# Second-layer attention: the per-query negated maximum reaches its bias row by DMA alone, without the TensorE transpose through PSUM bank 7

A Trainium2 kernel in raw Bass, reviewed for correctness before it was run.

## The reference

~~~python
import numpy as np
import jax
import jax.numpy as jnp
def _softmax(x, axis=-1):
    return jax.nn.softmax(x, axis=axis)
def _gelu(x):
    return jax.nn.gelu(x, approximate=True)
def _silu(x):
    return jax.nn.silu(x)
def _sigmoid(x):
    return jax.nn.sigmoid(x)
def _layernorm(x, axis=-1, eps=1e-05):
    m = jnp.mean(x, axis=axis, keepdims=True)
    v = jnp.var(x, axis=axis, keepdims=True)
    return (x - m) / jnp.sqrt(v + eps)
def _scatter_add(tgt, idx, src, axis=0):
    return tgt.at[idx].add(src)
def _segment_sum(src, seg, n):
    return jax.ops.segment_sum(src, seg, n)
kernel_name = 'mk_flamingo_gated_d2_seqx_r8_10b4d6'
def setup_inputs(seed: int=0):
    np.random.seed(seed)
    _w = jnp.asarray
    def _rec_inputs():
        import jax
        import jax.numpy as jnp
        _rk = jax.random.key(seed)
        x = 7.22e-05 + 1 * jax.random.normal(jax.random.fold_in(_rk, 1), (4, 256, 256), jnp.float32)
        _lenS = 256 - jax.random.randint(jax.random.fold_in(_rk, 7), (4,), 0, max(1, 256 // 4) + 1, jnp.int32)
        _lenS2 = 1601 - jax.random.randint(jax.random.fold_in(_rk, 8), (4,), 0, max(1, 1601 // 4) + 1, jnp.int32)
        _ctx_1024P = jax.random.normal(jax.random.fold_in(_rk, 11), (4, 16, 128), jnp.float32)
        _ctx_1024c = jax.random.dirichlet(jax.random.fold_in(_rk, 511), 0.3 * jnp.ones((16,), jnp.float32), (4, 1601))
        _ctx_1024t = jnp.einsum('bsk,bkd->bsd', _ctx_1024c, _ctx_1024P)
        _ctx_1024t = _ctx_1024t * jax.lax.rsqrt(jnp.mean(jnp.square(_ctx_1024t)) + 1e-12) * 0.953939
        ctx_1024 = -0.000673644 + 1.00013 * (_ctx_1024t + 0.3 * jax.random.normal(jax.random.fold_in(_rk, 611), (4, 1601, 128), jnp.float32))
        _validS = jnp.arange(256)[None, :] < _lenS[:, None]
        _validS2 = jnp.arange(1601)[None, :] < _lenS2[:, None]
        _causal = jnp.tril(jnp.ones((256, 256), dtype=bool))
        mask_BxS2_bf1 = jnp.ones((4, 1601), dtype=bool)
        _g = jax.random.normal(jax.random.fold_in(_rk, 9001), (2, 2), jnp.float32)
        _g = jnp.sign(_g) * jnp.maximum(jnp.abs(_g), 1.0) + (_g == 0) * 1.0
        g_xattn = _g[0]
        g_ffn = _g[1]
        return (x, ctx_1024, mask_BxS2_bf1, g_xattn, g_ffn)
    x, ctx_1024, mask_BxS2_bf1, g_xattn, g_ffn = _rec_inputs()
    def _L0_xattn_setup():
        import jax, jax.numpy as jnp
        import numpy as np
        B, S1, S2, DCA = (2, 256, 128, 16)
        QDIM, KDIM, H = (256, 128, 16)
        HD = QDIM // H
        SCALE = HD ** (-0.5)
        EPS = 1e-06
        DCA_WEIGHT = 1.0
        def _ln(t, w, b):
            m = jnp.mean(t, axis=-1, keepdims=True)
            v = jnp.var(t, axis=-1, keepdims=True)
            return (t - m) * jax.lax.rsqrt(v + EPS) * w + b
        def _attn(q, k, v):
            s = jnp.einsum('bhqd,bhkd->bhqk', q, k) * SCALE
            p = jax.nn.softmax(s, axis=-1)
            return jnp.einsum('bhqk,bhkd->bhqd', p, v)
        key = jax.random.key(seed)
        ks = jax.random.split(key, 8)
        w = lambda k, shape: jax.random.normal(k, shape, jnp.float32) * 0.02
        return {'x': jax.random.normal(ks[0], (B, S1, QDIM), jnp.float32), 'y': jax.random.normal(ks[1], (B, S2 + DCA, KDIM), jnp.float32), 'Wq': w(ks[2], (QDIM, QDIM)), 'bq': jnp.zeros((QDIM,), jnp.float32), 'Wk': w(ks[3], (KDIM, QDIM)), 'bk': jnp.zeros((QDIM,), jnp.float32), 'Wv': w(ks[4], (KDIM, QDIM)), 'bv': jnp.zeros((QDIM,), jnp.float32), 'Wkv_dca': w(ks[5], (KDIM, 2 * QDIM)), 'bkv_dca': jnp.zeros((2 * QDIM,), jnp.float32), 'qn_w': jnp.ones((HD,), jnp.float32), 'qn_b': jnp.zeros((HD,), jnp.float32), 'kn_w': jnp.ones((HD,), jnp.float32), 'kn_b': jnp.zeros((HD,), jnp.float32), 'kn_dca_w': jnp.ones((HD,), jnp.float32), 'kn_dca_b': jnp.zeros((HD,), jnp.float32), 'Wo': w(ks[6], (QDIM, QDIM)), 'bo': jnp.zeros((QDIM,), jnp.float32)}
    _L0_xattn_all = _L0_xattn_setup()
    _L0_xattn_in = {k: v for k, v in _L0_xattn_all.items() if k in ('Wq', 'bq', 'Wk', 'bk', 'Wv', 'bv', 'Wkv_dca', 'bkv_dca', 'qn_w', 'qn_b', 'kn_w', 'kn_b', 'kn_dca_w', 'kn_dca_b', 'Wo', 'bo')}
    del _L0_xattn_all
    def _L0_ffn_setup():
        import jax, jax.numpy as jnp
        import numpy as np
        B, S, EMB = (4, 256, 256)
        LAT, HID = (64, 128)
        E, K = (16, 8)
        SCALE = 2.5
        def _w(key, shape, fan_in):
            return jax.random.normal(key, shape, jnp.float32) * fan_in ** (-0.5)
        def _sqrelu(x):
            return jnp.square(jax.nn.relu(x))
        key = jax.random.key(seed)
        ks = jax.random.split(key, 11)
        return {'x': jax.random.normal(ks[0], (B, S, EMB), jnp.float32), 'sw1': _w(ks[1], (HID, EMB), EMB), 'swg': _w(ks[2], (HID, EMB), EMB), 'sw2': _w(ks[3], (EMB, HID), HID), 'rw1': _w(ks[4], (E, HID, LAT), LAT), 'rwg': _w(ks[5], (E, HID, LAT), LAT), 'rw2': _w(ks[6], (E, LAT, HID), HID), 'Wg': _w(ks[7], (E, EMB), EMB), 'Wdown': _w(ks[8], (LAT, EMB), EMB), 'Wup': _w(ks[9], (EMB, LAT), LAT), 'biases': jnp.zeros((E,), jnp.float32)}
    _L0_ffn_all = _L0_ffn_setup()
    _L0_ffn_in = {k: v for k, v in _L0_ffn_all.items() if k in ('sw1', 'swg', 'sw2', 'rw1', 'rwg', 'rw2', 'Wg', 'Wdown', 'Wup', 'biases')}
    del _L0_ffn_all
    def _L1_xattn_setup():
        import jax, jax.numpy as jnp
        import numpy as np
        N_HEADS = 16
        N_KV_HEADS = 8
        HEAD_DIM = 128
        D_TEXT = 256
        D_VISION = 128
        GROUPS = N_HEADS // N_KV_HEADS
        key = jax.random.key(seed)
        ks = jax.random.split(key, 6)
        B, T_text, T_vis = (4, 256, 72)
        text_hidden = jax.random.normal(ks[0], (B, T_text, D_TEXT), dtype=jnp.float32)
        vision_tokens = jax.random.normal(ks[1], (B, T_vis, D_VISION), dtype=jnp.float32)
        vision_mask = jnp.ones((B, T_vis), dtype=bool)
        s = 0.02
        Wq = jax.random.normal(ks[2], (D_TEXT, N_HEADS * HEAD_DIM), dtype=jnp.float32) * s
        Wk = jax.random.normal(ks[3], (D_VISION, N_KV_HEADS * HEAD_DIM), dtype=jnp.float32) * s
        Wv = jax.random.normal(ks[4], (D_VISION, N_KV_HEADS * HEAD_DIM), dtype=jnp.float32) * s
        Wo = jax.random.normal(ks[5], (N_HEADS * HEAD_DIM, D_TEXT), dtype=jnp.float32) * s
        return {'text_hidden': text_hidden, 'vision_tokens': vision_tokens, 'vision_mask': vision_mask, 'Wq': Wq, 'Wk': Wk, 'Wv': Wv, 'Wo': Wo}
    _L1_xattn_all = _L1_xattn_setup()
    _L1_xattn_in = {k: v for k, v in _L1_xattn_all.items() if k in ('Wq', 'Wk', 'Wv', 'Wo')}
    del _L1_xattn_all
    def _L1_ffn_setup():
        import jax, jax.numpy as jnp
        import numpy as np
        D_MODEL = 256
        D_EXPERT = 1024
        EPS = 1e-08
        def ternary_quant(w):
            scale = jnp.mean(jnp.abs(w)) + EPS
            q = jnp.clip(jnp.round(w / scale), -1.0, 1.0) * scale
            return w + jax.lax.stop_gradient(q - w)
        key = jax.random.key(seed)
        k_x, k_up, k_gate, k_down = jax.random.split(key, 4)
        std_in = 1.0 / np.sqrt(D_MODEL)
        std_exp = 1.0 / np.sqrt(D_EXPERT)
        return {'x': jax.random.normal(k_x, (4, 256, D_MODEL), dtype=jnp.float32), 'W_up': jax.random.normal(k_up, (D_EXPERT, D_MODEL), dtype=jnp.float32) * std_in, 'W_gate': jax.random.normal(k_gate, (D_EXPERT, D_MODEL), dtype=jnp.float32) * std_in, 'W_down': jax.random.normal(k_down, (D_MODEL, D_EXPERT), dtype=jnp.float32) * std_exp}
    _L1_ffn_all = _L1_ffn_setup()
    _L1_ffn_in = {k: v for k, v in _L1_ffn_all.items() if k in ('W_up', 'W_gate', 'W_down')}
    del _L1_ffn_all
    return {'x': x, 'ctx_1024': ctx_1024, 'mask_BxS2_bf1': mask_BxS2_bf1, 'g_xattn': g_xattn, 'g_ffn': g_ffn, 'L0_xattn_Wq': _L0_xattn_in['Wq'], 'L0_xattn_bq': _L0_xattn_in['bq'], 'L0_xattn_Wk': _L0_xattn_in['Wk'], 'L0_xattn_bk': _L0_xattn_in['bk'], 'L0_xattn_Wv': _L0_xattn_in['Wv'], 'L0_xattn_bv': _L0_xattn_in['bv'], 'L0_xattn_Wkv_dca': _L0_xattn_in['Wkv_dca'], 'L0_xattn_bkv_dca': _L0_xattn_in['bkv_dca'], 'L0_xattn_qn_w': _L0_xattn_in['qn_w'], 'L0_xattn_qn_b': _L0_xattn_in['qn_b'], 'L0_xattn_kn_w': _L0_xattn_in['kn_w'], 'L0_xattn_kn_b': _L0_xattn_in['kn_b'], 'L0_xattn_kn_dca_w': _L0_xattn_in['kn_dca_w'], 'L0_xattn_kn_dca_b': _L0_xattn_in['kn_dca_b'], 'L0_xattn_Wo': _L0_xattn_in['Wo'], 'L0_xattn_bo': _L0_xattn_in['bo'], 'L0_ffn_sw1': _L0_ffn_in['sw1'], 'L0_ffn_swg': _L0_ffn_in['swg'], 'L0_ffn_sw2': _L0_ffn_in['sw2'], 'L0_ffn_rw1': _L0_ffn_in['rw1'], 'L0_ffn_rwg': _L0_ffn_in['rwg'], 'L0_ffn_rw2': _L0_ffn_in['rw2'], 'L0_ffn_Wg': _L0_ffn_in['Wg'], 'L0_ffn_Wdown': _L0_ffn_in['Wdown'], 'L0_ffn_Wup': _L0_ffn_in['Wup'], 'L0_ffn_biases': _L0_ffn_in['biases'], 'L1_xattn_Wq': _L1_xattn_in['Wq'], 'L1_xattn_Wk': _L1_xattn_in['Wk'], 'L1_xattn_Wv': _L1_xattn_in['Wv'], 'L1_xattn_Wo': _L1_xattn_in['Wo'], 'L1_ffn_W_up': _L1_ffn_in['W_up'], 'L1_ffn_W_gate': _L1_ffn_in['W_gate'], 'L1_ffn_W_down': _L1_ffn_in['W_down']}
def reference(x, ctx_1024, mask_BxS2_bf1, g_xattn, g_ffn, L0_xattn_Wq, L0_xattn_bq, L0_xattn_Wk, L0_xattn_bk, L0_xattn_Wv, L0_xattn_bv, L0_xattn_Wkv_dca, L0_xattn_bkv_dca, L0_xattn_qn_w, L0_xattn_qn_b, L0_xattn_kn_w, L0_xattn_kn_b, L0_xattn_kn_dca_w, L0_xattn_kn_dca_b, L0_xattn_Wo, L0_xattn_bo, L0_ffn_sw1, L0_ffn_swg, L0_ffn_sw2, L0_ffn_rw1, L0_ffn_rwg, L0_ffn_rw2, L0_ffn_Wg, L0_ffn_Wdown, L0_ffn_Wup, L0_ffn_biases, L1_xattn_Wq, L1_xattn_Wk, L1_xattn_Wv, L1_xattn_Wo, L1_ffn_W_up, L1_ffn_W_gate, L1_ffn_W_down):
    import jax
    import jax.numpy as jnp
    def _L0_xattn_ref(x, y, Wq, bq, Wk, bk, Wv, bv, Wkv_dca, bkv_dca, qn_w, qn_b, kn_w, kn_b, kn_dca_w, kn_dca_b, Wo, bo):
        import jax, jax.numpy as jnp
        import numpy as np
        B, S1, S2, DCA = (2, 256, 128, 16)
        QDIM, KDIM, H = (256, 128, 16)
        HD = QDIM // H
        SCALE = HD ** (-0.5)
        EPS = 1e-06
        DCA_WEIGHT = 1.0
        def _ln(t, w, b):
            m = jnp.mean(t, axis=-1, keepdims=True)
            v = jnp.var(t, axis=-1, keepdims=True)
            return (t - m) * jax.lax.rsqrt(v + EPS) * w + b
        def _attn(q, k, v):
            s = jnp.einsum('bhqd,bhkd->bhqk', q, k) * SCALE
            p = jax.nn.softmax(s, axis=-1)
            return jnp.einsum('bhqk,bhkd->bhqd', p, v)
        b, s1, _ = x.shape
        y_dca = y[:, -DCA:, :]
        y_main = y[:, :-DCA, :]
        kv_dca = (y_dca @ Wkv_dca + bkv_dca).reshape(b, DCA, 2, H, HD)
        k_dca = _ln(kv_dca[:, :, 0], kn_dca_w, kn_dca_b)
        v_dca = kv_dca[:, :, 1]
        s2 = y_main.shape[1]
        q = _ln((x @ Wq + bq).reshape(b, s1, H, HD), qn_w, qn_b)
        kv = jnp.concatenate([y_main @ Wk + bk, y_main @ Wv + bv], axis=-1)
        kv = kv.reshape(b, s2, H, 2 * HD)
        k = _ln(kv[..., :HD], kn_w, kn_b)
        v = kv[..., HD:]
        qT = q.transpose(0, 2, 1, 3)
        ctx = _attn(qT, k.transpose(0, 2, 1, 3), v.transpose(0, 2, 1, 3))
        ctx = ctx.transpose(0, 2, 1, 3).reshape(b, s1, QDIM)
        ctx_dca = _attn(qT, k_dca.transpose(0, 2, 1, 3), v_dca.transpose(0, 2, 1, 3))
        ctx_dca = ctx_dca.transpose(0, 2, 1, 3).reshape(b, s1, QDIM)
        ctx = ctx + DCA_WEIGHT * ctx_dca
        return ctx @ Wo + bo
    def _L0_ffn_ref(x, sw1, swg, sw2, rw1, rwg, rw2, Wg, Wdown, Wup, biases):
        import jax, jax.numpy as jnp
        import numpy as np
        B, S, EMB = (4, 256, 256)
        LAT, HID = (64, 128)
        E, K = (16, 8)
        SCALE = 2.5
        def _w(key, shape, fan_in):
            return jax.random.normal(key, shape, jnp.float32) * fan_in ** (-0.5)
        def _sqrelu(x):
            return jnp.square(jax.nn.relu(x))
        b, s, d = x.shape
        x2 = x.reshape(-1, d)
        shared = x2 @ sw1.T * _sqrelu(x2 @ swg.T) @ sw2.T
        xl = x2 @ Wdown.T
        probas = jax.nn.sigmoid(x2 @ Wg.T)
        _, idx = jax.lax.top_k(probas + biases, K)
        p = jnp.take_along_axis(probas, idx, axis=-1)
        p = p / p.sum(-1, keepdims=True) * SCALE
        T = x2.shape[0]
        w_dense = jnp.zeros((T, E), x2.dtype).at[jnp.arange(T)[:, None], idx].add(p)
        acc = jnp.zeros_like(xl)
        for e in range(E):
            ye = xl @ rw1[e].T * _sqrelu(xl @ rwg[e].T) @ rw2[e].T
            acc = acc + w_dense[:, e:e + 1] * ye
        out = shared + acc @ Wup.T
        return out.reshape(b, s, d)
    def _L1_xattn_ref(text_hidden, vision_tokens, vision_mask, Wq, Wk, Wv, Wo):
        import jax, jax.numpy as jnp
        import numpy as np
        N_HEADS = 16
        N_KV_HEADS = 8
        HEAD_DIM = 128
        D_TEXT = 256
        D_VISION = 128
        GROUPS = N_HEADS // N_KV_HEADS
        B, T_text, _ = text_hidden.shape
        T_vis = vision_tokens.shape[1]
        scale = jnp.float32(np.sqrt(HEAD_DIM))
        q = (text_hidden @ Wq).reshape(B, T_text, N_HEADS, HEAD_DIM).transpose(0, 2, 1, 3)
        k = (vision_tokens @ Wk).reshape(B, T_vis, N_KV_HEADS, HEAD_DIM).transpose(0, 2, 1, 3)
        v = (vision_tokens @ Wv).reshape(B, T_vis, N_KV_HEADS, HEAD_DIM).transpose(0, 2, 1, 3)
        k = jnp.repeat(k, GROUPS, axis=1)
        v = jnp.repeat(v, GROUPS, axis=1)
        scores = jnp.einsum('bhtd,bhsd->bhts', q, k) / scale
        mask = vision_mask[:, None, None, :]
        scores = jnp.where(mask, scores, -jnp.inf)
        attn = jax.nn.softmax(scores, axis=-1)
        attn = jnp.nan_to_num(attn, nan=0.0)
        out = jnp.einsum('bhts,bhsd->bhtd', attn, v)
        out = out.transpose(0, 2, 1, 3).reshape(B, T_text, N_HEADS * HEAD_DIM)
        return out @ Wo
    def _L1_ffn_ref(x, W_up, W_gate, W_down):
        import jax, jax.numpy as jnp
        import numpy as np
        D_MODEL = 256
        D_EXPERT = 1024
        EPS = 1e-08
        def ternary_quant(w):
            scale = jnp.mean(jnp.abs(w)) + EPS
            q = jnp.clip(jnp.round(w / scale), -1.0, 1.0) * scale
            return w + jax.lax.stop_gradient(q - w)
        wu = ternary_quant(W_up)
        wg = ternary_quant(W_gate)
        wd = ternary_quant(W_down)
        up = jnp.einsum('bsd,ed->bse', x, wu)
        gate = jnp.einsum('bsd,ed->bse', x, wg)
        hidden = jax.nn.silu(up) * gate
        return jnp.einsum('bse,de->bsd', hidden, wd)
    x = x + jnp.tanh(g_xattn[0]) * _L0_xattn_ref(_layernorm(x, axis=-1), ctx_1024, L0_xattn_Wq, L0_xattn_bq, L0_xattn_Wk, L0_xattn_bk, L0_xattn_Wv, L0_xattn_bv, L0_xattn_Wkv_dca, L0_xattn_bkv_dca, L0_xattn_qn_w, L0_xattn_qn_b, L0_xattn_kn_w, L0_xattn_kn_b, L0_xattn_kn_dca_w, L0_xattn_kn_dca_b, L0_xattn_Wo, L0_xattn_bo)
    x = x + jnp.tanh(g_ffn[0]) * _L0_ffn_ref(_layernorm(x, axis=-1), L0_ffn_sw1, L0_ffn_swg, L0_ffn_sw2, L0_ffn_rw1, L0_ffn_rwg, L0_ffn_rw2, L0_ffn_Wg, L0_ffn_Wdown, L0_ffn_Wup, L0_ffn_biases)
    x = x + jnp.tanh(g_xattn[1]) * _L1_xattn_ref(_layernorm(x, axis=-1), ctx_1024, mask_BxS2_bf1, L1_xattn_Wq, L1_xattn_Wk, L1_xattn_Wv, L1_xattn_Wo)
    x = x + jnp.tanh(g_ffn[1]) * _L1_ffn_ref(_layernorm(x, axis=-1), L1_ffn_W_up, L1_ffn_W_gate, L1_ffn_W_down)
    return x
_drawn_inputs = setup_inputs
def setup_inputs(seed=0):
    import zlib
    import numpy as np
    out = dict(_drawn_inputs(seed))
    spreads = {'g_ffn': (-1.0, 0.6),
     'L0_xattn_bq': (0.0, 0.344),
     'L0_xattn_bk': (0.0, 0.1),
     'L0_xattn_bv': (0.0, 0.1),
     'L0_xattn_bkv_dca': (0.0, 0.1),
     'L0_xattn_qn_w': (1.0, 0.6),
     'L0_xattn_qn_b': (0.0, 0.362),
     'L0_xattn_kn_w': (1.0, 0.6),
     'L0_xattn_kn_b': (0.0, 0.8),
     'L0_xattn_kn_dca_w': (1.0, 0.6),
     'L0_xattn_kn_dca_b': (0.0, 0.8),
     'L0_xattn_bo': (0.0, 0.1),
     'L0_ffn_biases': (0.0, 0.1)}
    factors = {'L1_xattn_Wq': 8.0, 'L1_xattn_Wk': 8.0}
    for name, (base, spread) in spreads.items():
        noise = np.random.default_rng([zlib.crc32(name.encode()), seed]).standard_normal(out[name].shape)
        drawn = base * np.exp(spread * noise) if base else spread * noise
        out[name] = jnp.asarray(drawn.astype(out[name].dtype))
    for name, factor in factors.items():
        out[name] = (out[name] * factor).astype(out[name].dtype)
    return out
~~~

## The kernel before

This version passed the check below.

Parts that the change does not touch are left out, as marked.

~~~python
from contextlib import ExitStack
import concourse.bass as bass
from concourse import mybir
F32 = mybir.dt.float32
BF16 = mybir.dt.bfloat16
U8 = mybir.dt.uint8
I32 = mybir.dt.int32
ALU = mybir.AluOpType
ACT = mybir.ActivationFunctionType
AX = mybir.AxisListType
B, S, D, KD = 4, 256, 256, 128
S2, NDCA = 1601, 16
NMAIN = S2 - NDCA
NKT = 13
TAIL = S2 - 12 * 128
TMAIN = NMAIN - 12 * 128
H = 16
NT = B * S // 128
E = 16
NG = B * 8
SCALE1 = 1.0 / float(128.0 ** 0.5)
NEG = 1e30
HALF = 801
INS = ["x", "ctxT", "ctxk", "mrow", "mcol", "mtail", "gates", "wk0", "wv0", "wo0", "bo0", "prm",
# ... lines 25 to 28 left out
NF = 3
STEPPED = ((1, 0), (1, 1), (1, 2))
# ... lines 31 to 38 left out
class Plan:
    def __init__(self):
# ... lines 41 to 46 left out
        self.stage3()
    def fill(self, bank, *piece):
        self.slot[piece] = (bank, self.fills[bank])
        self.fills[bank] += 1
# ... lines 51 to 344 left out
    def stage1(self):
        to = self.main
        def piece(*p, bank=None):
            if bank is not None:
                self.fill(bank, *p)
            to.append(p)
        def fold():
            for h in range(H):
# ... lines 353 to 389 left out
        for s in range(2 * E + 2):
            if s < 2 * E:
                for k in (1, 0, 2):
                    self.fill(3 * (s % 2) + k, "up", s, k)
                piece("up", s)
            next(ends, None)
# ... lines 396 to 420 left out
    def qproj(self, g, bank=4):
        self.fill(bank, "qp", g)
        self.main.append(("qp", g))
        yield
        yield
        self.main.append(("ql", g))
        yield
    def turn(self, g, first):
        self.turns += g > 0
        return 4 + self.turns % 3 if g else first
    def maxima(self, g):
        for k in range(9):
            if k < 8:
                self.fill(self.turn(g, 4), "md", g, k // 2, k % 2)
                self.main.append(("md", g, k // 2, k % 2))
                yield
            if k:
                self.fill(self.turn(g, 5), "mb", g, (k - 1) // 2, (k - 1) % 2)
                self.main.append(("mb", g, (k - 1) // 2, (k - 1) % 2))
                yield
        self.main.append(("mf", g))
        yield
        yield
        yield
        self.fill(7, "m1n", g)
        self.main.append(("m1n", g))
        yield
        self.rowed.add(g)
        self.main.append(("m1r", g))
        yield
    def stage2(self):
        to = self.main
        rowed = self.rowed
        ntile = [0]
        def piece(*p, bank=None):
            if bank is not None:
                self.fill(bank, *p)
            to.append(p)
        def masked(b):
            assert b < 2 or ("m1n", 8 * (b - 1) - 1) in self.slot
            assert ("m1n", 8 * b) not in self.slot
            for k in range(7):
                piece("mk", b, k)
                yield
        def context(b):
            piece("cxl", b)
            yield
            yield
            for kind in ("cx", "cz", "cy"):
                for half in range(2):
                    piece(kind, b, half)
                    yield
        def values(b):
            piece("vl", b)
            yield
            for q in range(3):
                piece("vc", b, q)
                yield
            yield
        def ternary(*which):
            for i in which:
                piece("twl", i)
# ... lines 483 to 495 left out
        def finish(g):
# ... lines 497 to 499 left out
            if last:
                piece("xh", 0)
                for t in range(2):
                    self.fill(4 + t, "o1p", B - 1, t)
                    piece("o1h", t)
            yield
# ... lines 506 to 528 left out
        for s in range(ns + LAG1 + 1):
            g, kt = s // NKT, s % NKT
            now[0] = s
            while g < NG and g not in rowed:
                next(mgs)
                paced[0] += 1
# ... lines 535 to 598 left out
def program(nc, a, out):
    root = ExitStack()
    with root:
        T, V, A, G, SP = nc.tensor, nc.vector, nc.scalar, nc.gpsimd, nc.sync
# ... lines 603 to 605 left out
        def sem(name):
            return root.enter_context(nc.semaphore(name))
# ... lines 608 to 616 left out
        arena = root.enter_context(nc.sbuf_tensor("arena", [128, 207 * 256], F32))
# ... lines 618 to 639 left out
        BK = [root.enter_context(nc.psum_tensor(f"BK{i}", [128, 512], F32)) for i in range(8)]
# ... lines 641 to 653 left out
        KB = 1024
# ... lines 655 to 675 left out
        Q = sb("Q", [128, 2, 8, 256], BF16, L0b)
# ... lines 677 to 736 left out
        M1h, M1l = (sb(f"M1{i}", [128, 2, H, 128], BF16, Region(p0_at + 8 * KB * i, p0_at + 8 * KB * (i + 1))) for i in range(2))
        CTa, CTb = Region(base, va1_at), Region(va1_at, p0_at)
        ctl = sb("ctl", [128, B, S2], BF16, CTa)
        dch = [sb(f"dch{b}", [128, S2 - 256], BF16, CTa) for b in range(B)]
        cth = sb("cth", [128, B, S2], BF16, CTb)
        MK = Region(kst1_at, q_end - 16 * KB)
        mb8 = sb("mb8", [128, S2], U8, MK)
        mst = sb("mst", [128, 8], F32, MK)
        cmb = sb("cmb", [128, 2, HALF], BF16, MK)
        cmd = sb("cmd", [128, 2, HALF], BF16, MK)
        qh_lo = MK.at
        qh = sb("qh", [128, 3, 512], BF16, MK)
        ql = sb("ql", [128, 3, 512], BF16, MK)
        rl = sb("rl", [128, 3, 512], BF16, MK)
        CK, L1 = Region(81 * KB, kst1_at), Region(q_end)
        SM = Region(p0_at + 16 * KB, 81 * KB)
        ckh = sb("ckh", [128, B, NKT, 128], BF16, CK)
        ckl = sb("ckl", [128, B, NKT, 128], BF16, CK)
        junk = sb("junk", [128, 512], BF16, CTa)
        P1 = [sb(f"P1_{i}", [128, 512], F32, CK) for i in range(NR)]
        mcb = sb("mcb", [128, B, NKT], F32, CK)
        mc8 = sb("mc8", [128, B, 12], U8, CK)
        mt8 = sb("mt8", [128, B], U8, CK)
        mp1 = sb("mp1", [128, 4, 2], F32, CTb)
        mm1 = sb("mm1", [128, 4], F32, CTb)
        onb = sb("onb", [128, 128], BF16, CTb)
        on1 = sb("on1", [128, 128], F32, CTb)
        ones = sb("ones", [128, 128], F32, CTb)
        dn = sb("dn", [128, 8], F32, CTb)
        mng = sb("mng", [4, 2, 128], BF16, CTb)
        Ph = [sb(f"Ph_{i}", [128, 512], BF16, (L1, CTb)[i == 0]) for i in range(NR)]
        Pl = [sb(f"Pl_{i}", [128, 512], BF16, (L1, SM)[i == 0]) for i in range(NR)]
        ckf = sb("ckf", [128, NKT, 128], F32, L1)
        low_ = arena[:, (L1.at - 6656) // 4:(L1.at - 6656) // 4 + 256].bitcast(BF16)
        mrw = sb("mrw", [128, 2, 512], BF16, SM)
        acc = sb("acc", [128, 2, 512], F32, L1)
        rc = sb("rc", [128, 512], F32, L1)
        oN = sb("oN", [128, H, S], F32, L1)
        tw = [sb(f"tw{i}", [128, 2048], BF16, L1) for i in range(3)]
        wr = sb("wr", [128, 2048], F32, L1)
        asum = sb("asum", [128, 3], F32, L1)
        as4 = sb("as4", [128, 4], F32, L1)
        sc = sb("sc", [128, 3], F32, L1)
        hs_ = sb("hs_", [128, 3, 2], F32, L1)
        F1 = Region(base, 107 * KB)
        ctf = [ctf0] + [wr[:, 0:S2]] * 3
        p_at = rwv[:, 0:2048].bitcast(BF16)
        wr_at = wr.bitcast(BF16)
        xh = sb("xh", [128, 2, 2, 512], BF16, F1)
        xlo = sb("xlo", [128, 2, 2, 512], BF16, F1)
        sg = sb("sg", [128, NF, 512], F32, F1)
# ... lines 788 to 796 left out
        rowd = [nc.dram_tensor(f"rowd{i}", (16, 128), BF16, kind="Internal").ap() for i in range(2)]
        rowf = nc.dram_tensor("rowf", (512,), F32, kind="Internal").ap()
# ... lines 799 to 809 left out
        rows = [sem(f"rows{i}") for i in range(2)]
        bounced1 = [sem(f"bounced1{i}") for i in range(2)]
        rows1 = [sem(f"rows1{i}") for i in range(2)]
        stored = sem("stored")
# ... lines 814 to 830 left out
        def scaled(b, r):
            return (scaled_pool, 5 * b - 4 + r) if b else (scaled_dve, r or 5)
        def summed(u):
            return (ss_dve, u + 1) if u < 5 else (ss_pool, u - 4)
# ... lines 835 to 839 left out
        for u in range(11 * B):
            wide = u % 11 not in ((4, 5, 9, 10) if u >= 11 else (3, 4, 9, 10))
            on_pool = wide and (u >= 11 or u % 2 == 1)
            splits.append((on_pool, sum(p == on_pool for p, _ in splits) + 1))
        def split(u):
            on_pool, n = splits[u]
# ... lines 846 to 918 left out
        def pe_norm_turn(turn, b):
            buf = norm_buffer(turn)
            i, n = slot["ln", turn, b]
            pe.wait_ge(ld_id, 16)
            pe.wait_ge(free[i], n)
            pe.wait_ge(norm1, 8 * (turn - 1) + 2 * b + 2) if turn else pe.wait_ge(norm0, 2 * b + 2)
            for k in range(2):
                for c in range(2):
                    j = 2 * c + k
                    t = T.transpose(BK[7][:, 128 * j:128 * j + 128], buf[:, k, 128 * c:128 * c + 128], idn[:, :])
            t.then_inc(full[7], 1)
        mask_done, mk_done, mx_ready = (sem(n) for n in ("mask_done", "mk_done", "mx_ready"))
# ... lines 931 to 933 left out
        def dve_mask(b, k):
# ... lines 935 to 951 left out
            elif k == 4:
# ... lines 953 to 955 left out
                dve.wait_ge(dve_chain.sem, dve_chain.n)
                V.tensor_scalar(mst[:, 6:7], mst[:, 5:6], 1.0, None, ALU.max).then_inc(dve_chain.sem, dve_chain.up())
                dve.wait_ge(dve_chain.sem, dve_chain.n)
                V.reciprocal(mst[:, 7:8], mst[:, 6:7]).then_inc(dve_chain.sem, dve_chain.up())
# ... lines 960 to 968 left out
                if k == 6:
                    t.then_inc(mk_done, 1)
        def pool_mask(b, k):
            if k == 6:
                kept, _ = mask_temp(b)
                pool.wait_ge(mk_done, b + 1)
                if b >= 2:
                    pool.wait_ge(*filled("mb", 8 * (b - 1) - 1, 3, 1))
                for lo, hi in ((0, 401), (401, HALF)):
                    G.tensor_copy(cmb[:, b % 2, lo:hi], kept[:, S2 - HALF + lo:S2 - HALF + hi])
                    t = G.tensor_tensor(cmd[:, b % 2, lo:hi], kept[:, lo:hi], kept[:, S2 - HALF + lo:S2 - HALF + hi],
                                        ALU.subtract)
                t.then_inc(mx_ready, 1)
        rw_split, sel_done, z3_done, wt_zeroed, xl_done, hs_done, pw3_done, r2_done, dn_done, ct_done, ct_high = (
            sem(n) for n in ("rw_split", "sel_done", "z3_done", "wt_zeroed", "xl_done", "hs_done", "pw3_done", "r2_done",
                             "dn_done", "ct_done", "ct_high"))
        ct_step, ct_step_high = sem("ct_step"), sem("ct_step_high")
        ac_done = sem("ac_done")
        mcb_done, q_high, max1_done, p_high, p_low, summed1, pv_done, recip_out, recip_row, ck_high, ck_low, tern_done = (
            sem(n) for n in ("mcb_done", "q_high", "max1_done", "p_high", "p_low", "summed1", "pv_done",
                             "recip_out", "recip_row", "ck_high", "ck_low", "tern_done"))
        l1_set, t_lt, t_half, dn_recip, pv_taken = (sem(n) for n in ("l1_set", "t_lt", "t_half", "dn_recip", "pv_taken"))
        def prep_over(queue):
            queue.wait_ge(*filled("qr", B - 1, 6))
            queue.wait_ge(*emptied("kt", B - 1, 1, 3))
            queue.wait_ge(*split(11 * B - 2))
            queue.wait_ge(*split(11 * B - 1))
            queue.wait_ge(*scaled(B - 1, 4))
            for hf_ in range(2):
                queue.wait_ge(slotted[hf_], 384 * (B - 1))
        def project1(i, t2, lo, hi):
            for h in range(lo, hi):
                t = mm(BK[i][:, 0:256], oN[:, h, 128 * t2:128 * t2 + 128], N1[:, h, :], start=(h == 0), stop=(h == H - 1))
            return t
        def tensor_main():
            for piece in plan.main:
                kind, arg = piece[0], piece[1:]
                i, n = slot.get(piece, (None, None))
                if n is not None:
                    pe.wait_ge(free[i], n)
                if kind == "ln3":
                    pe_norm_turn(*arg)
                elif kind == "kv":
# ... lines 1012 to 1019 left out
                elif kind == "q":
# ... lines 1021 to 1023 left out
                    pe.wait_ge(wk_centred, 2)
                    mm(BK[i][:, 0:256], xnT[:, 0, tok:tok + 128], wk[:, 2, :], stop=False)
                    mm(BK[i][:, 0:256], xnT[:, 1, tok:tok + 128], wk[:, 3, :], start=False).then_inc(full[i], 1)
                elif kind == "qt":
                    b, = arg
                    pe.wait_ge(*scaled(b, 0))
                    for j in range(4):
                        t = T.transpose(BK[i][:, 128 * j:128 * j + 128],
                                        kc[:, 14 + j % 2, 128 * (j // 2):128 * (j // 2) + 128], idn[:, :])
                    t.then_inc(full[i], 1)
                elif kind == "kt":
# ... lines 1035 to 1037 left out
                    if c < 3:
                        for j in range(4):
                            t = T.transpose(BK[i][:, 128 * j:128 * j + 128], kc[:, 4 * c + j, cs], idn[:, :])
                    else:
                        T.transpose(BK[i][:, 0:TAIL], kc[0:TAIL, 12, cs], idn[0:TAIL, 0:TAIL])
                        t = T.transpose(BK[i][:, 128:128 + TAIL], kc[0:TAIL, 13, cs], idn[0:TAIL, 0:TAIL])
                    t.then_inc(full[i], 1)
                elif kind == "bvt":
                    pe.wait_ge(bv_done, 1)
                    for c in range(2):
                        t = T.transpose(BK[i][:, 128 * c:128 * c + 128], wv[:, 2, 128 * c:128 * c + 128], idn[:, :])
                    t.then_inc(full[i], 1)
                elif kind == "bvo":
                    pe.wait_ge(*emptied("bvt"))
                    pe.wait_ge(ld_wo, 16)
                    mm(BK[i][:, 0:256], ocT[:, 0, 0:128], wo[:, 0, :], stop=False)
                    mm(BK[i][:, 0:256], ocT[:, 1, 0:128], wo[:, 1, :], start=False).then_inc(full[i], 1)
                elif kind == "qr":
                    b, p = arg
# ... lines 1057 to 1059 left out
                    for j in range(2):
                        o = BK[i][:, 256 * j:256 * j + 256]
                        mm(o, rsb[:, (p + j) % 4, 2, :], qth[:, w_], stop=False)
                        t = mm(o, rsb[:, (p + j) % 4, 3, :], qtl[:, w_], start=False)
                    t.then_inc(full[i], 1)
                elif kind == "kr":
# ... lines 1066 to 1070 left out
                    pe.wait_ge(rsb_done, 1)
                    mm(BK[i][:, 0:m], rsb[:, p % 4, 0, :], kth[p // 4][:, w_], stop=False)
                    mm(BK[i][:, 0:m], rsb[:, p % 4, 1, :], ktl[p // 4][:, w_], start=False).then_inc(full[i], 1)
                elif kind == "mx":
                    g, u, c = arg
# ... lines 1076 to 1095 left out
                elif kind == "mneg":
                    g, = arg
                    pe.wait_ge(max_done, g + 1)
                    T.transpose(BK[i][0:16, 0:128], mmx[:, g % 2, :], idn[:, :]).then_inc(full[i], 1)
                elif kind == "sc":
                    s, = arg
# ... lines 1102 to 1186 left out
                elif kind == "wt":
# ... lines 1188 to 1190 left out
                    for k in range(4):
                        t = T.transpose(BK[i][0:64, 128 * k:128 * k + 128],
                                        pw3[:, 4 * ch + k, :, :].rearrange("p a e -> p (a e)"), idn[:, :])
                    t.then_inc(full[i], 1)
                elif kind == "up":
# ... lines 1196 to 1198 left out
                    for m in (1, 0):
                        i, n = slot["up", s, m]
                        pe.wait_ge(free[i], n)
                        pe.wait_ge(rw_split, 8)
                        mm(BK[i][:, :], rwh[:, m, 128 * e:128 * e + 128], xl[:, ch, :], stop=False)
                        mm(BK[i][:, :], rwl[:, m, 128 * e:128 * e + 128], xl[:, ch, :], start=False).then_inc(full[i], 1)
                    i, n = slot["up", s, 2]
                    pe.wait_ge(free[i], n)
                    pe.wait_ge(sel_done, 1)
# ... lines 1208 to 1220 left out
                elif kind == "tl":
# ... lines 1222 to 1225 left out
                    pe.wait_ge(ld_moe["sw2"], 16)
                    mm(o, hsh[:, ch, 128 * k:128 * k + 128], w2[:, :], stop=False)
                    pe.wait_ge(ac_done, ch + 1)
                    pe.wait_ge(ld_moe["Wu"], 16)
                    mm(o, xlX[:, 128 * k:128 * k + 128], wu_[:, :], start=False).then_inc(full[i], 1)
                elif kind == "qp":
                    g, = arg
                    b = g // 8
                    pe.wait_ge(*emptied("ln", 2, b))
                    pe.wait_ge(m1_split, H)
                    for j in range(2):
                        for dt in range(2):
                            o, high, xh_ = BK[i][:, 256 * j:256 * j + 256], M1h[:, dt, 2 * (g % 8) + j, :], xq[:, dt, b, 0, :]
                            mm(o, high, xh_, start=(dt == 0), stop=False)
                            mm(o, high, xq[:, dt, b, 1, :], start=False, stop=False)
                            t = mm(o, M1l[:, dt, 2 * (g % 8) + j, :], xh_, start=False, stop=(dt == 1))
                    t.then_inc(full[i], 1)
                elif kind in ("md", "mb"):
                    g, u, hf_ = arg
                    lo, hi = ((0, 512), (512, HALF))[hf_]
                    pe.wait_ge(q_high, g + 1)
                    pe.wait_ge(mx_ready, g // 8 + 1)
                    mm(BK[i][:, 0:hi - lo], qh[:, g % 3, 128 * u:128 * u + 128],
                       (cmd if kind == "md" else cmb)[:, g // 8 % 2, lo:hi]).then_inc(full[i], 1)
                elif kind == "m1n":
                    g, = arg
                    pe.wait_ge(max1_done, g + 1)
                    T.transpose(BK[7][0:4, 0:128], mm1[:, :], idn[:, :]).then_inc(full[7], 1)
                elif kind == "s1":
                    s, = arg
                    g, kt = s // NKT, s % NKT
                    b, r, m = g // 8, g % 3, rows_of(kt)[0]
                    ks = slice(128 * kt, 128 * kt + m)
                    high = cth[:, b, ks] if kt < 2 else dch[b][:, 128 * kt - 256:128 * kt - 256 + m]
                    o = BK[i][0:m, :]
                    pe.wait_ge(*emptied("qp", g))
                    if kt < 2:
                        pe.wait_ge(rows1[g % 2], 16 * (g // 2 + 1))
                        pe.wait_ge(l1_set, 4)
                        mm(o, onb[:, 0:m], mrw[:, g % 2, :], stop=False)
                    mm(o, high, qh[:, r, :], start=False, stop=False)
                    mm(o, high, ql[:, r, :], start=False, stop=False)
                    mm(o, ctl[:, b, ks], qh[:, r, :], start=False).then_inc(full[i], 1)
                elif kind == "v1":
                    s, = arg
                    g, kt = s // NKT, s % NKT
                    b, k, m = g // 8, s % NR, rows_of(kt)[0]
                    j = 2 + g % 2
                    pe.wait_ge(p_low, s + 1)
                    pe.wait_ge(ck_low, 3 * b + 3)
                    if kt == 0:
                        pe.wait_ge(pv_taken, g - 1)
                    mm(BK[j][:, :], ckh[0:m, b, kt, :], Ph[k][0:m, :], start=(kt == 0), stop=False)
                    mm(BK[j][:, :], ckl[0:m, b, kt, :], Ph[k][0:m, :], start=False, stop=False)
                    mm(BK[j][:, :], ckh[0:m, b, kt, :], Pl[k][0:m, :], start=False,
                       stop=(kt == NKT - 1)).then_inc(pv_done, 1)
                elif kind == "o1a":
                    g, = arg
                    pe.wait_ge(summed1, 12 * (g + 1))
                    pe.wait_ge(l1_set, 4)
                    for u in range(4):
                        t = mm(BK[7][:, u:u + 1], acc[:, g % 2, 128 * u:128 * u + 128], ones[:, 0:1])
                    t.then_inc(full[7], 1)
                elif kind == "o1h":
                    t2, = arg
                    i, n = slot["o1p", B - 1, t2]
                    pe.wait_ge(free[i], n)
                    pe.wait_ge(pv_taken, 8 * B - 1)
# ... lines 1294 to 1311 left out
        def vector_main():
# ... lines 1313 to 1322 left out
            for piece in plan.main:
                kind, arg = piece[0], piece[1:]
                i, n = slot.get(piece, (None, None))
                if kind == "ln3" and arg[0] == 2:
                    dve_norm_low(arg[1])
# ... lines 1328 to 1369 left out
                elif kind == "scale":
                    b, r = arg
                    lo, hi, m = ((14, 16, 128), (0, 4, 128), (4, 8, 128), (8, 12, 128), (12, 14, TAIL))[r]
                    if b == 0:
                        dve.wait_ge(ss_root, r or 5)
                        V.reciprocal(ss[0:m, lo:hi, :], ss[0:m, lo:hi, :]).then_inc(ss_recip, 1)
                        v = kc[0:m, lo:hi, :].rearrange("p k (h d) -> p (k h) d", d=16)
                        dve.wait_ge(ss_recip, r or 5)
                        V.tensor_tensor(v, v, ss[0:m, lo:hi, :].rearrange("p k h -> p (k h)").unsqueeze(2)
                                        .to_broadcast([m, (hi - lo) * 16, 16]), ALU.mult).then_inc(scaled_dve, 1)
# ... lines 1380 to 1400 left out
                elif kind == "mx":
                    g, u, c = arg
                    dve.wait_ge(full[i], n + 1)
                    dve.wait_ge(max_done, g - 1)
                    V.tensor_reduce(mxp[:, g % 2, u, c:c + 1], BK[i][:, :], AX.X, ALU.max).then_inc(free[i], 1)
                elif kind == "mt":
                    g, r = arg
# ... lines 1408 to 1411 left out
                    V.tensor_reduce(mmx[:, g % 2, 8 * r + 4:8 * r + 8], mb[:, :, TMAIN:TAIL], AX.X,
                                    ALU.max).then_inc(free[i], 1)
                elif kind == "mm":
                    g, = arg
                    dve.wait_ge(*emptied("mt", g, 0))
                    dve.wait_ge(*emptied("mt", g, 1))
                    V.tensor_reduce(mmx[:, g % 2, :].rearrange("p (r k v) -> p r k v", r=2, k=2)[:, :, 0, :],
                                    mxp[:, g % 2, :, :].rearrange("p (r v) c -> p r v c", r=2), AX.X,
                                    ALU.max).then_inc(max_done, 1)
                elif kind == "mneg":
                    g, = arg
# ... lines 1423 to 1462 left out
                elif kind == "ra":
# ... lines 1464 to 1474 left out
                    for k in range(4 * ch, 4 * ch + 4):
                        V.max(m8[:, k, :], pb[:, k, :]).then_inc(dve_chain.sem, dve_chain.up())
                elif kind == "rb":
                    ch, = arg
# ... lines 1479 to 1525 left out
                elif kind == "up":
                    s, = arg
                    k = s % 2
                    (g1, n1), (g3, n3) = slot["up", s, 0], slot["up", s, 2]
                    dve.wait_ge(r2_done, s + 1)
                    dve.wait_ge(full[g1], n1 + 1)
# ... lines 1532 to 1552 left out
                elif kind == "ql":
                    g, = arg
                    i, n = slot["qp", g]
                    dve.wait_ge(full[i], n + 1)
                    dve.wait_ge(q_high, g + 1)
                    V.tensor_tensor(ql[:, g % 3, :], BK[i][:, :], qh[:, g % 3, :], ALU.subtract).then_inc(free[i], 1)
                elif kind == "mb":
                    g, u, hf_ = arg
                    k, w = 8 * g + 2 * u + hf_, (512, HALF - 512)[hf_]
                    dve.wait_ge(full[i], n + 1)
                    dve.wait_ge(*emptied("md", g, u, hf_))
                    dve.wait_ge(p_used, 208)
                    dve.wait_ge(max1_done, g)
                    if k:
                        dve.wait_ge(*emptied("mb", (k - 1) // 8, (k - 1) % 8 // 2, (k - 1) % 2))
                    V.tensor_tensor_reduce(out=junk[:, 0:w], in0=BK[i][:, 0:w], in1=rl[:, k % 3, 0:w], scale=1.0,
                                           scalar=-3e38, op0=ALU.add, op1=ALU.max,
                                           accum_out=mp1[:, u, hf_:hf_ + 1]).then_inc(free[i], 1)
                elif kind == "mf":
                    g, = arg
                    dve.wait_ge(*emptied("mb", g, 3, 1))
                    V.tensor_reduce(mm1[:, :], mp1[:, :, :], AX.X, ALU.max).then_inc(max1_done, 1)
                elif kind == "m1n":
                    g, = arg
                    dve.wait_ge(full[7], n + 1)
                    dve.wait_ge(bounced1[g % 2], 16 * (g // 2))
                    V.tensor_scalar(mng[:, g % 2, :], BK[7][0:4, 0:128], -1e20, -1.0, ALU.max, ALU.mult).then_inc(free[7], 1)
                elif kind == "r1":
                    s, = arg
                    k, m = s % NR, rows_of(s % NKT)[0]
                    dve.wait_ge(p_high, s + 1)
                    if s < NR:
                        dve.wait_ge(*filled("oD", B - 1))
                    dve.wait_ge(pv_done, s - NR + 1)
                    V.tensor_tensor(Pl[k][0:m, :], P1[k][0:m, :], Ph[k][0:m, :], ALU.subtract).then_inc(p_low, 1)
                elif kind == "o1a":
                    dve.wait_ge(full[7], n + 1)
                    dve.wait_ge(recip_out, 16 * arg[0])
                    V.tensor_scalar(dn[:, 0:4], BK[7][:, 0:4], 1e-30, None, ALU.max).then_inc(free[7], 1)
                    dve.wait_ge(free[7], n + 1)
                    V.reciprocal(dn[:, 4:8], dn[:, 0:4]).then_inc(dn_recip, 1)
                elif kind == "o1c":
                    g, = arg
                    h = 2 * (g % 8)
                    j = 2 + g % 2
                    dve.wait_ge(recip_row, 16 * (g + 1))
                    dve.wait_ge(pv_done, 13 * (g + 1))
                    if g >= 8:
# ... lines 1601 to 1646 left out
        def scalar_main():
            for piece in plan.main:
                kind, arg = piece[0], piece[1:]
                i, n = slot.get(piece, (None, None))
                if kind == "lr" or kind == "ln1" and arg not in STEPPED and (arg[0] or arg[1] == 0):
                    act_norm_root(*arg)
                elif kind == "ln3":
# ... lines 1654 to 1828 left out
                elif kind == "s1":
# ... lines 1830 to 1839 left out
                    if s >= NR:
                        go, ko = (s - NR) // NKT, (s - NR) % NKT
                        act.wait_ge(summed1, 12 * go + max(ko, 1))
                    A.activation(P1[k][0:m, :], BK[i][0:m, :], ACT.Exp, scale=SCALE1,
                                 bias=mcb[0:m, b, kt:kt + 1]).then_inc(free[i], 1)
# ... lines 1845 to 1861 left out
        def gpsimd_main():
# ... lines 1863 to 1880 left out
            for piece in plan.main:
# ... lines 1882 to 1980 left out
                elif kind == "l1set":
# ... lines 1982 to 1984 left out
                    G.memset(ones[:, :], 1.0).then_inc(l1_set, 1)
                    G.memset(onb[:, :], 1.0).then_inc(l1_set, 1)
                    G.memset(mrw[:, :, :], 0.0).then_inc(l1_set, 1)
        def sync_main():
            SP.dma_start(wk[:, :, :], a["wk0"]).then_inc(ld_wk, 16)
# ... lines 1990 to 1992 left out
            SP.dma_start(x_sb[:, 0:2, :], xv[:, 0:2, :]).then_inc(ld_x[0], 16)
            SP.dma_start(idn[:, :], a["ident"]).then_inc(ld_id, 16)
            SP.dma_start(gat[:, :], a["gates"].partition_broadcast(128)).then_inc(ld_g, 16)
            SP.dma_start(rsf, a["rsel"]).then_inc(ld_rs, 16)
# ... lines 1997 to 2001 left out
            for piece in plan.main:
# ... lines 2003 to 2020 left out
                elif kind == "mneg":
# ... lines 2022 to 2024 left out
                    sp.wait_ge(rows[k], 32 * (g // 2))
                    SP.dma_start(rowd[k], mneg[:, k, :]).then_inc(bounced[k], 16)
                elif kind == "mrow":
                    g, = arg
                    b, qd, k = g // 4, g % 4, g % 2
                    sp.wait_ge(bounced[k], 16 * (g // 2 + 1))
                    for r in range(2):
                        SP.dma_start(Q[64 * r + 48:64 * r + 50, b % 2, 2 * qd:2 * qd + 2, :],
                                     rowd[k][8 * r:8 * r + 8, :].rearrange("(k p t) n -> k p (t n)", k=2, p=2)
                                     ).then_inc(rows[k], 16)
                elif kind == "moeld":
# ... lines 2036 to 2061 left out
                    sp.wait_ge(*emptied("fold", H - 1))
                    SP.dma_start(mb8[:, :], a["mrow"][0].partition_broadcast(128)).then_inc(ld_row, 16)
                elif kind == "vl":
                    b, = arg
                    sp.wait_ge(*filled("up", 2 * E - 1, 2))
                    sp.wait_ge(ck_low, 3 * b)
                    SP.dma_start(ckf[:, 0:12, :], a["ctxk"][b, 0:1536, :].rearrange("(k p) d -> p k d", p=128)
                                 ).then_inc(ld_l1["ctxk"], 16)
                    SP.dma_start(ckf[0:TAIL, 12, :], a["ctxk"][b, 1536:S2, :]).then_inc(ld_l1["ctxk"], 16)
                elif kind == "cxl":
                    b, = arg
                    sp.wait_ge(ct_done, 2 * b)
                    sp.wait_ge(mx_ready, b)
                    SP.dma_start(ctf[b], a["ctxT"][b]).then_inc(ld_ctf[b], 16)
                elif kind == "mk" and arg[0] and arg[1] == 0:
                    b = arg[0]
                    sp.wait_ge(mask_done, b)
                    SP.dma_start(mb8[:, :], a["mrow"][b].partition_broadcast(128)).then_inc(ld_row, 16)
                elif kind == "m1r":
                    g, = arg
                    k = g % 2
                    sp.wait_ge(*emptied("m1n", g))
                    sp.wait_ge(rows1[k], 16 * (g // 2))
                    SP.dma_start(rowd[k][0:4, :], mng[:, k, :]).then_inc(bounced1[k], 16)
                    sp.wait_ge(bounced1[k], 16 * (g // 2 + 1))
                    sp.wait_ge(l1_set, 4)
                    if g >= 2:
                        sp.wait_ge(*filled("s1", 13 * (g - 1) - 1))
                    SP.dma_start(mrw[0:1, k, :], rowd[k][0:4, :].rearrange("(o u) n -> o (u n)", o=1)
                                 ).then_inc(rows1[k], 16)
                elif kind == "o1b":
                    g, = arg
                    sp.wait_ge(dn_recip, g + 1)
                    sp.wait_ge(recip_row, 16 * g)
                    SP.dma_start(rowf.rearrange("(p u) -> p u", u=4), dn[:, 4:8]).then_inc(recip_out, 16)
                    sp.wait_ge(recip_out, 16 * (g + 1))
                    sp.wait_ge(pv_taken, g)
                    SP.dma_start(rc[:, :], rowf.partition_broadcast(128)).then_inc(recip_row, 16)
                elif kind == "twl":
                    k, = arg
                    sp.wait_ge(tern_done, 4 * k)
                    sp.wait_ge(mx_ready, 4)
                    SP.dma_start(wr[:, :], a[("wup", "wgate", "wdown")[k]]).then_inc(ld_l1["tern"], 16)
                elif kind == "mcl":
                    sp.wait_ge(ct_done, 2)
# ... lines 2107 to 2113 left out
        def tensor_ffn():
            for piece in plan.ffn:
                kind, arg = piece[0], piece[1:]
                i, n = slot.get(piece, (None, None))
                if n is not None:
                    pe.wait_ge(free[i], n)
                if kind == "ln3":
                    pe_norm_turn(*arg)
                elif kind == "hid":
                    k, = arg
                    ch, es = k // 8, slice(128 * (k % 8), 128 * (k % 8) + 128)
                    for w, key in ((up_w, "hu"), (ga_w, "hg")):
                        i, n = slot[key, k]
                        pe.wait_ge(free[i], n)
                        pe.wait_ge(xh_done, ch + 1)
                        mm(BK[i][:, :], w[:, 0, es], xh[:, ch, 0, :], stop=False)
                        mm(BK[i][:, :], w[:, 1, es], xh[:, ch, 1, :], start=False, stop=False)
                        pe.wait_ge(xlo_done, ch + 1)
                        mm(BK[i][:, :], w[:, 0, es], xlo[:, ch, 0, :], start=False, stop=False)
                        mm(BK[i][:, :], w[:, 1, es], xlo[:, ch, 1, :], start=False).then_inc(full[i], 1)
                elif kind == "pj":
                    ch, k = arg
# ... lines 2136 to 2141 left out
        def vector_ffn():
            V.tensor_tensor(gs[:, :], tg[:, 3:4], sc[:, 2:3], ALU.mult).then_inc(gs_done, 1)
            for piece in plan.ffn:
                kind, arg = piece[0], piece[1:]
                i, n = slot.get(piece, (None, None))
                if kind == "ln1":
                    dve_norm_stats(*arg)
# ... lines 2149 to 2152 left out
                elif kind in ("hid", "hs"):
# ... lines 2154 to 2159 left out
                    if kind == "hid":
                        j = k % NF
                        (b0, n0), (b1, n1) = slot["hu", k], slot["hg", k]
                        dve.wait_ge(full[b0], n0 + 1)
                        dve.wait_ge(sg_done, k + 1)
# ... lines 2165 to 2238 left out
def layout(i):
# ... lines 2240 to 2253 left out
    def col(w):
        return np.tile(w, 8)
# ... lines 2256 to 2299 left out
def kernel(**inputs):
# ... lines 2301 to 2306 left out
    for name in INS:
        v = laid[name]
        arrays[f"in_{name}"] = v
        aps[name] = nc.dram_tensor(f"in_{name}", v.shape, _mybir.dt.from_np(v.dtype), kind="ExternalInput").ap()
    out = nc.dram_tensor("out_0", (4, 256, 256), _mybir.dt.float32, kind="ExternalOutput").ap()
# ... lines 2312 to 2315 left out
~~~

## The change

The second attention layer subtracts a per-query bound from its scores by multiplying a row of negated maxima by ones. Previously the [128, 4] maxima were transposed on TensorE into bank 7, negated into a [4, 128] tile and bounced through DRAM into one row. Now VectorE negates the [128, 4] maxima in place of the transpose step, the DRAM bounce flattens them in partition-major order, and the score matmul reads the row with a strided pattern that restores query order. This drops one PE instruction, one PSUM fill and one cross-engine round trip per group.

~~~diff
--- before.py
+++ after.py
@@ -441,10 +441,8 @@
         self.main.append(("mf", g))
         yield
         yield
         yield
-        self.fill(7, "m1n", g)
-        self.main.append(("m1n", g))
         yield
         self.rowed.add(g)
         self.main.append(("m1r", g))
         yield
@@ -456,10 +454,10 @@
             if bank is not None:
                 self.fill(bank, *p)
             to.append(p)
         def masked(b):
-            assert b < 2 or ("m1n", 8 * (b - 1) - 1) in self.slot
-            assert ("m1n", 8 * b) not in self.slot
+            assert b < 2 or 8 * (b - 1) - 1 in self.rowed
+            assert 8 * b not in self.rowed
             for k in range(7):
                 piece("mk", b, k)
                 yield
         def context(b):
@@ -762,9 +760,9 @@
         onb = sb("onb", [128, 128], BF16, CTb)
         on1 = sb("on1", [128, 128], F32, CTb)
         ones = sb("ones", [128, 128], F32, CTb)
         dn = sb("dn", [128, 8], F32, CTb)
-        mng = sb("mng", [4, 2, 128], BF16, CTb)
+        mng = sb("mng", [128, 2, 4], BF16, CTb)
         Ph = [sb(f"Ph_{i}", [128, 512], BF16, (L1, CTb)[i == 0]) for i in range(NR)]
         Pl = [sb(f"Pl_{i}", [128, 512], BF16, (L1, SM)[i == 0]) for i in range(NR)]
         ckf = sb("ckf", [128, NKT, 128], F32, L1)
         low_ = arena[:, (L1.at - 6656) // 4:(L1.at - 6656) // 4 + 256].bitcast(BF16)
@@ -986,8 +984,9 @@
         ac_done = sem("ac_done")
         mcb_done, q_high, max1_done, p_high, p_low, summed1, pv_done, recip_out, recip_row, ck_high, ck_low, tern_done = (
             sem(n) for n in ("mcb_done", "q_high", "max1_done", "p_high", "p_low", "summed1", "pv_done",
                              "recip_out", "recip_row", "ck_high", "ck_low", "tern_done"))
+        max1_neg = sem("max1_neg")
         l1_set, t_lt, t_half, dn_recip, pv_taken = (sem(n) for n in ("l1_set", "t_lt", "t_half", "dn_recip", "pv_taken"))
         def prep_over(queue):
             queue.wait_ge(*filled("qr", B - 1, 6))
             queue.wait_ge(*emptied("kt", B - 1, 1, 3))
@@ -1246,12 +1245,8 @@
                     pe.wait_ge(q_high, g + 1)
                     pe.wait_ge(mx_ready, g // 8 + 1)
                     mm(BK[i][:, 0:hi - lo], qh[:, g % 3, 128 * u:128 * u + 128],
                        (cmd if kind == "md" else cmb)[:, g // 8 % 2, lo:hi]).then_inc(full[i], 1)
-                elif kind == "m1n":
-                    g, = arg
-                    pe.wait_ge(max1_done, g + 1)
-                    T.transpose(BK[7][0:4, 0:128], mm1[:, :], idn[:, :]).then_inc(full[7], 1)
                 elif kind == "s1":
                     s, = arg
                     g, kt = s // NKT, s % NKT
                     b, r, m = g // 8, g % 3, rows_of(kt)[0]
@@ -1261,9 +1256,9 @@
                     pe.wait_ge(*emptied("qp", g))
                     if kt < 2:
                         pe.wait_ge(rows1[g % 2], 16 * (g // 2 + 1))
                         pe.wait_ge(l1_set, 4)
-                        mm(o, onb[:, 0:m], mrw[:, g % 2, :], stop=False)
+                        mm(o, onb[:, 0:m], mrw[:, g % 2, :].rearrange("p (n u) -> p u n", u=4), stop=False)
                     mm(o, high, qh[:, r, :], start=False, stop=False)
                     mm(o, high, ql[:, r, :], start=False, stop=False)
                     mm(o, ctl[:, b, ks], qh[:, r, :], start=False).then_inc(full[i], 1)
                 elif kind == "v1":
@@ -1571,13 +1566,11 @@
                 elif kind == "mf":
                     g, = arg
                     dve.wait_ge(*emptied("mb", g, 3, 1))
                     V.tensor_reduce(mm1[:, :], mp1[:, :, :], AX.X, ALU.max).then_inc(max1_done, 1)
-                elif kind == "m1n":
-                    g, = arg
-                    dve.wait_ge(full[7], n + 1)
+                    dve.wait_ge(max1_done, g + 1)
                     dve.wait_ge(bounced1[g % 2], 16 * (g // 2))
-                    V.tensor_scalar(mng[:, g % 2, :], BK[7][0:4, 0:128], -1e20, -1.0, ALU.max, ALU.mult).then_inc(free[7], 1)
+                    V.tensor_scalar(mng[:, g % 2, :], mm1[:, :], -1e20, -1.0, ALU.max, ALU.mult).then_inc(max1_neg, 1)
                 elif kind == "r1":
                     s, = arg
                     k, m = s % NR, rows_of(s % NKT)[0]
                     dve.wait_ge(p_high, s + 1)
@@ -2079,11 +2072,11 @@
                     SP.dma_start(mb8[:, :], a["mrow"][b].partition_broadcast(128)).then_inc(ld_row, 16)
                 elif kind == "m1r":
                     g, = arg
                     k = g % 2
-                    sp.wait_ge(*emptied("m1n", g))
+                    sp.wait_ge(max1_neg, g + 1)
                     sp.wait_ge(rows1[k], 16 * (g // 2))
-                    SP.dma_start(rowd[k][0:4, :], mng[:, k, :]).then_inc(bounced1[k], 16)
+                    SP.dma_start(rowd[k][0:4, :].rearrange("a (b u) -> (a b) u", u=4), mng[:, k, :]).then_inc(bounced1[k], 16)
                     sp.wait_ge(bounced1[k], 16 * (g // 2 + 1))
                     sp.wait_ge(l1_set, 4)
                     if g >= 2:
                         sp.wait_ge(*filled("s1", 13 * (g - 1) - 1))
~~~

## The check

The check is the build for the chip, then a run in the instruction-level simulator with its race detector on. The run must end, and the outputs must be finite and agree with the reference within bounds. The ways it can end:

A. it passes
B. a data race: two accesses to the same memory (SBUF, PSUM or DRAM) that nothing orders, a PSUM bank conflict among them
C. a semaphore race: a wait that different increments can meet, or an increment or clear that is not ordered with a wait and can change what the wait sees
D. deadlock or hang: instructions wait on each other for ever, whether the build finds the cycle, the simulator stops, or the run times out
E. NaN or inf turns up in an output or on the way
F. wrong values: finite, but they differ from the reference by more than the check allows
G. a read of memory that was never written or still holds another tile's data, or an access out of bounds
H. the build refuses the kernel: no space, an operand or instruction that the hardware rules do not allow, or a check of the builder such as low-precision accumulation
I. the chip stops the program with an error

## The review, before the run

**Layout.** `mm1[p, u]` is the maximum for query column 128u+p, because "md" and "mb" use `qh[:, g % 3, 128 * u:128 * u + 128]` as the stationary operand. The new DMA writes `rowd[k][0:4, :].rearrange("a (b u) -> (a b) u", u=4)`. With a=4 and b=32, the strides 128 and 4 merge, giving a [128, 4] view in which element (p, u) is flat word 4p+u. The readback into `mrw[0:1, k, :]` keeps flat order. The matmul view `"p (n u) -> p u n"` puts word 4n+u at output column 128u+n, which is `mm1[n, u]`. The permutation closes. Rows 1 to 127 of `mrw` are still zero from the memset.

**RAW on `mm1`.** The negation now follows the reduction on the same engine. The Trainium skill's VectorE page says the pipeline drain does not make such a read safe. `dve.wait_ge(max1_done, g + 1)` stands between the two, and "mf" increments `max1_done` once per group, so the count is exact.

**WAR on `mm1`.** The reduction of group g+1 overwrites what the negation of group g reads. No wait on `max1_neg` exists on VectorE. However, "mf" of g+1 waits for `emptied("mb", g, 3, 1)` with its own g. That increment comes from a VectorE instruction issued after the negation, and each "mb" also waits for the one before it. In-order completion on one engine therefore covers it. `pool_mask` already relies on that rule on Pool, where one increment on its last instruction publishes four.

**`mng`.** The slot g%2 is rewritten at g+2 after `bounced1[g % 2] >= 16 * (g // 2)`. At g=2 that is 16, the completion of group 0's bounce. The DMA reads after `max1_neg >= g + 1`, and the negation is the only incrementer. Both sides are ordered.

**`rowd` and `mrw`.** The write of `rowd` still waits for `rows1[k] >= 16 * (g // 2)`. The read waits for `bounced1` at 16(g//2+1). The `mrw` overwrite still waits for the last "s1" of group g-2. Against the first layer's use of `rowd`, the chain runs through `dve.wait_ge(p_used, 208)` in "mb", then "mf", then `max1_neg`.

**Bank 7.** The fill, the PE handler and the VectorE release were all removed together. `slot` numbers the remaining fills, so "o1a" and the norm turns stay consistent. All shown references to "m1n" are gone. A leftover lookup in an omitted part would stop the build, but none is visible.

**Deadlock.** VectorE now waits on `bounced1` a few pieces earlier, inside "mf". The DMA it needs belongs to "m1r" of g-2, which precedes it in plan order. On SP the previous "m1r", for g-3, waits for the last "s1" of group g-5. Three `qh` slots keep maxima from running that far ahead. The number of yields in `maxima` is unchanged.

**Assertions.** The first assertion in `masked` now needs `rowed`, one yield later than the old slot entry. The second is one yield looser. The main loop ensures that the current group is in `rowed` before attention reaches it.

**Space.** `mng` shrinks from 512 to 16 bytes per partition but now spans 128 partitions. `Ph_0`, the next allocation shown in `CTb`, moves down by up to 496 bytes, into the span the old `mng` and `Ph_0` covered together. Neighbours such as `mm1` and `mp1` already use all partitions after `p_used` reaches 208. The L0 buffers underneath are not shown, so a small doubt remains.

**Numerics.** The max with -1e20, the multiply by -1 and the rounding to bf16 are unchanged. Only an fp32 transpose is gone. All 512 words are written before any is read.

**Least trust.** `mm(o, onb[:, 0:m], mrw[:, g % 2, :].rearrange("p (n u) -> p u n", u=4), stop=False)` pairs a [128, 4, 128] moving operand with a 2-D [m, 512] output. The element counts agree (512) and the partition step is untouched. The 8-byte stride should cost only speed. A builder that demanded equal shapes would refuse it.

A 0.82, B 0.05, C 0.01, D 0.02, E 0.005, F 0.03, G 0.01, H 0.05, I 0.005

Forecast: A

## The result

The version passed the check.

## An earlier try

An earlier version of this change deadlocked:

~~~text
DeadlockException: Deadlock detected!
simulate(): machine quiescent with 7 timeline(s) still parked — deadlock:
  core 0 I-12666: parked on SemWait { wait: SyncWait { sync_type: semaphore, id: 225, ant_name: Some("q_high"), wait_mode: sem_ge_imm, wait_value: Some(10), wait_reg: None }, receive_overhead_ns: 7 }
  core 0 I-12668: parked on DeviceAcquire { device: Engine { engine: DVE, component: WAIT_STAGE }, role: OTHER, parts: DeviceParts { mask: 65535, mode: 0 } }
  core 0 I-17744: parked on SemWait { wait: SyncWait { sync_type: semaphore, id: 100, ant_name: Some("full0"), wait_mode: sem_ge_imm, wait_value: Some(215), wait_reg: None }, receive_overhead_ns: 8 }
  core 0 I-17746: parked on DeviceAcquire { device: Engine { engine: Activation, component: WAIT_STAGE }, role: OTHER, parts: DeviceParts { mask: 65535, mode: 0 } }
  core 0 I-21200: parked on SemWait { wait: SyncWait { sync_type: semaphore, id: 108, ant_name: Some("free0"), wait_mode: sem_ge_imm, wait_value: Some(214), wait_reg: None }, receive_overhead_ns: 8 }
[cut]
~~~

From that version to this one:

~~~diff
--- before.py
+++ after.py
@@ -433,18 +433,20 @@
             if k < 8:
                 self.fill(self.turn(g, 4), "md", g, k // 2, k % 2)
                 self.main.append(("md", g, k // 2, k % 2))
                 yield
             if k:
                 self.fill(self.turn(g, 5), "mb", g, (k - 1) // 2, (k - 1) % 2)
                 self.main.append(("mb", g, (k - 1) // 2, (k - 1) % 2))
                 yield
         self.main.append(("mf", g))
+        yield
+        yield
         yield
         yield
         self.rowed.add(g)
         self.main.append(("m1r", g))
         yield
     def stage2(self):
         to = self.main
         rowed = self.rowed
         ntile = [0]
~~~

## Which parts matter

Each of these was run through the same check:

- the change without its part at lines 1250 to 1253 (from `elif kind == "m1n":`) of the kernel before: passed the check
- the change without its part at lines 1265 to 1265 (from `mm(o, onb[:, 0:m], mrw[:, g % 2, :], stop=False)`) of the kernel before: passed the check

## Why

**Spacing in the plan.** This is the riskiest place, and a run decides it. In the kernel before, `maxima` yields four times between `("mf", g)` and `("m1r", g)`: three bare yields, then one after `("m1n", g)`. The passing version drops the piece and keeps all four. The earlier try had only two there, and the only difference printed between it and this version is the two restored yields. It deadlocked.

**What the log shows.** The value 10 matches `dve.wait_ge(q_high, g + 1)` with g = 9, in "ql". Another timeline, numbered two before one parked on Activation, waits for `full0` at 215, which is fill 214 of bank 0. A third waits for `free0` at 214, so fill 213 of bank 0 has not been released. The log names no engine for that third waiter. It could be `pe.wait_ge(free[i], n)` ahead of fill 214, or a wait for fill 213 to be emptied.

**A reading that fits, as inference.** Suppose ScalarE writes `qh` for group 9. It must then wait until the score matmuls that read slot 9 % 3 = 0 for group 6 have completed, and fill 214 would be one of those. If fill 213 is a score tile, ScalarE releases it by the `A.activation(P1[k][0:m, :], ...)` with `.then_inc(free[i], 1)`. If that exp stands later in ScalarE's order than the parked wait, then ScalarE waits for fill 214, fill 214 waits for the release of 213, and that release stands behind the parked wait. DVE at "ql" would only be a follower. The producer of `q_high`, the bank of each "s1" and the pacing loop are left out, and the log is cut, so the cycle is not proved. What is proved is that the spacing decides.

**Order of the row.** `mm1[p, u]` belongs to query column 128u + p. The bounce stores it at word 4p + u. The view `"p (n u) -> p u n"` returns word 4n + u to column 128u + n, so the order is right. The run without this part also passed. There, column c gets the maximum of query 128(c % 4) + c // 4, a wrong query for most columns. The check does not see it, because the row shifts all keys of a query by one constant ("s1" multiplies it in for `kt < 2`; the later tiles begin with `start=False`, which fits adding the differences in `dch` to a bank that already holds it) and the division by the summed weights ("o1a", then "rc") removes it. It can matter where exp overflows or underflows, where the sum falls below the 1e-30 floor in "o1a", or in rounding, and with these inputs that did not break the bounds. The pass of the full version therefore shows that the strided operand is accepted, and says nothing for the permutation itself.

**`mm1` and `mng`.** The reduction increments `max1_done`, and `dve.wait_ge(max1_done, g + 1)` stands before the negation. The negation increments `max1_neg` once per group, and `sp.wait_ge(max1_neg, g + 1)` stands before the bounce. Reuse of `mng` waits for `bounced1[g % 2]` at 16 * (g // 2). Without the first wait the negation could read a stale maximum, as the Trainium skill's VectorE page reports for two back-to-back Vector instructions with no semaphore; not run here.

**Bank 7.** The fill, the transpose and the release of "m1n" went together, so the remaining fill numbers still match. The run that kept the PE handler passed, because no "m1n" piece is in the plan and that branch is never taken. Dropping only the VectorE release while keeping the fill would have left a later bank 7 fill waiting; not run.

## On a chip

The bounce now writes 128 runs of 8 bytes instead of 4 runs of 256 bytes; the Trainium skill's DMA page says transfers under 512 B are below line rate and make the DMA engine read, modify and write, so its latency on a chip is open. The 8-byte step of the moving operand gives two hits per 16-byte line, which the SBUF page names as the minimum for full bandwidth. Nothing shown measures either on a chip.

## The review in hindsight

The forecast was right. The step that mattered most was the short line "The number of yields in `maxima` is unchanged". The earlier try shows that two fewer yields there end in a deadlock, so that count is what separates the two versions. The review gave it one sentence and no count of where the four yields lie.

One argument beside it had a narrow reach: "Three `qh` slots keep maxima from running that far ahead." It serves for the `bounced1` wait that it was given for. It does not show that the plan places the wait for a free slot safely: the earlier try also had three slots, and it stopped with DVE waiting for `q_high` at 10.

The permutation of the row was worked out correctly, but the review did not ask whether the check could see an error there. The bias is one constant per query and softmax removes it, which could be read from the "s1" and "o1a" code. The run without the strided view passed.

The doubt about the 3-D moving operand against a 2-D output was fair and closed by the run.

## What to carry to other kernels

When a step is removed from a hand-paced plan, keep its place in the schedule or count the pacing again: here the same change with two fewer yields deadlocked, and with them restored it passed. Remove the fill, the producer and the release of a bank together; a handler left without a piece was harmless. Before taking a pass as proof of a layout, ask whether the result depends on it: a per-query softmax bias in the wrong order passed the same check.
